# A change to a kernel

A Trainium2 kernel in raw Bass. Each change is traced through the code before it is run; then its result is given, and at the end why.

## The inputs

From the reference program:

~~~python
kernel_name = 'mk_cond_seq_d4_seqx_r4_44f69a'
~~~

The reference program's inputs, by name, type and shape:

~~~text
x: float32 [16, 256, 256]
cond_1024: float32 [16, 256]
L0_cond_wq: float32 [256, 256]
L0_cond_wk: float32 [64, 256]
L0_cond_wv: float32 [64, 256]
L0_cond_wo: float32 [256, 256]
L0_cond_w1: float32 [1024, 256]
L0_cond_b1: float32 [1024]
L0_cond_w2: float32 [256, 1024]
L0_cond_b2: float32 [256]
L0_cond_wc: float32 [1536, 256]
L0_cond_bc: float32 [1536]
L1_cond_Wqkv: float32 [256, 768]
L1_cond_Wproj: float32 [256, 256]
L1_cond_bproj: float32 [256]
L1_cond_W1: float32 [256, 1024]
L1_cond_b1: float32 [1024]
L1_cond_W2: float32 [1024, 256]
L1_cond_b2: float32 [256]
L1_cond_g1: float32 [256]
L1_cond_be1: float32 [256]
L1_cond_g2: float32 [256]
L1_cond_be2: float32 [256]
L1_cond_Wada: float32 [256, 1536]
L1_cond_bada: float32 [1536]
L2_cond_Wqkv: float32 [256, 768]
L2_cond_bqkv: float32 [768]
L2_cond_Wproj: float32 [256, 256]
L2_cond_bproj: float32 [256]
L2_cond_W1: float32 [256, 1024]
L2_cond_b1: float32 [1024]
L2_cond_W2: float32 [1024, 256]
L2_cond_b2: float32 [256]
L2_cond_Wt: float32 [256, 1536]
L2_cond_bt: float32 [1536]
L2_cond_g1: float32 [256]
L2_cond_be1: float32 [256]
L2_cond_g2: float32 [256]
L2_cond_be2: float32 [256]
L3_cond_g1: float32 [256]
L3_cond_g2: float32 [256]
L3_cond_w_qkv: float32 [256, 768]
L3_cond_b_qkv: float32 [768]
L3_cond_w_ao: float32 [256, 256]
L3_cond_b_ao: float32 [256]
L3_cond_w_fc: float32 [256, 2048]
L3_cond_b_fc: float32 [2048]
L3_cond_w_fo: float32 [1024, 256]
L3_cond_b_fo: float32 [256]
L3_cond_w_t1: float32 [256, 512]
L3_cond_b_t1: float32 [512]
L3_cond_w_t2: float32 [256, 1024]
L3_cond_b_t2: float32 [1024]
~~~

## The kernel

This version passes the check below. Parts that the changes do not touch are left out, as marked.

~~~python
import numpy as np
import concourse.bass as bass
from concourse import mybir
from contextlib import ExitStack
F32 = mybir.dt.float32
F32R = mybir.dt.float32r
BF16 = mybir.dt.bfloat16
ALU = mybir.AluOpType
ACT = mybir.ActivationFunctionType
AX = mybir.AxisListType
P = 128
NL = 4
NSEQ = 16
T = 256
D = 256
H = 16
HD = D // H
DFF = 1024
NT = T // P
KD = D // P
NJ = DFF // P
HB = H // 2
STK = 48
ROWS = 64
# ... lines 25 to 27 left out
NTILE = NL * NSEQ
SCALE = HD ** -0.5
MASKED = -1.0e30
EPS = (1e-5, 1e-5, 1e-5, float(np.finfo(np.float32).eps))
CAUSAL, ROPE = 1, 3
QKV_BIAS = (False, False, True, True)
WQ_COLS = (3 * D, 3 * D, 3 * D, 5 * D)
W1_COLS = (DFF, DFF, DFF, 2 * DFF)
V_SC1, V_SH1, V_SC2, V_SH2, V_G1, V_BE1, V_G2, V_BE2, V_BQ, V_BK, V_BV, V_BQR, V_BKR = range(0, 26, 2)
V_B1 = 26
V_T1 = 42
# ... lines 39 to 46 stand in the diff
SPLIT_AT = (12, 13)
def build(nc, a, out):
    ctx = ExitStack()
    with ctx:
        def sb(name, shape, dt=F32):
            return ctx.enter_context(nc.sbuf_tensor(name, shape, dt))
        def sem(name):
            return ctx.enter_context(nc.semaphore(name))
        X = sb("X", [P, NSEQ, NT, D])
        IDENT = sb("IDENT", [P, P])
        IDENTB = sb("IDENTB", [P, P], BF16)
        MASK = sb("MASK", [P, 2, NT, P], BF16)
        ROT = sb("ROT", [P, 2, T])
        VEC = sb("VEC", [P, NL, NVEC])
        COND = sb("COND", [P, NL, 8, NSEQ])
        HALF = sb("HALF", [P, NT])
        WQ = [[sb(f"WQ{p}{x}", [P, KD, max(WQ_COLS[p::2])], F32R) for x in "hl"] for p in range(2)]
        WO = [sb(f"WO{x}", [P, KD, D], F32R) for x in "hl"]
        XQ = sb("XQ", [P, NT, D])
        TOK = sb("TOK", [P, NT, D])
        ST1, ST2 = sb("ST1", [P, NT, 6]), sb("ST2", [P, NT, 6])
# ... lines 68 to 74 stand in the diff
        H2 = [sb(f"H2{x}", [P, KD, T], F32R) for x in "hl"]
        QHL = sb("QHL", [P, 2, KD, T], F32R)
        KHL = sb("KHL", [P, 2, KD, T], F32R)
        QS = sb("QS", [P, HB, T], F32R)
# ... lines 79 to 85 stand in the diff
        G = sb("G", [P, RING, T])
        GH = [sb(f"GH{x}", [P, RING, T], F32R) for x in "hl"]
        GA = sb("GA", [P, 2, D])
        GM = sb("GM", [P, 2, D])
        B = ctx.enter_context(nc.psum_tensor("B", [P, 8, 512], F32))
        def bank(n, parts=2):
            return B[:, n, :].rearrange("p (a b) -> p a b", a=parts)
        sp_x = [sem(f"sp_x{half}") for half in range(2)]
        sp_const, sp_cw, sp_gs = sem("sp_const"), [sem(f"sp_cw{l}") for l in range(NL)], sem("sp_gs")
        sp_raw = [sem(f"sp_raw{i}") for i in range(RAWS)]
        sp_ga, sp_gm, sp_out = (sem("sp_" + x) for x in ("ga", "gm", "out"))
        sp_stk, sp_mt = [[sem(f"sp_{x}{half}") for half in range(2)] for x in ("stk", "mt")]
        pe_h1, pe_q, pe_k, pe_v, pe_s, pe_mt, pe_st, pe_pv, pe_ot1, pe_ot2, pe_wo, pe_h2, pe_up, pe_dn = (
            sem("pe_" + x) for x in ("h1", "q", "k", "v", "s", "mt", "st", "pv", "ot1", "ot2", "wo", "h2", "up", "dn"))
        ac_h1, ac_v, ac_mt, ac_exp, ac_o, ac_ot, ac_h2, ac_g, ac_w = (
            sem("ac_" + x) for x in ("h1", "v", "mt", "exp", "o", "ot", "h2", "g", "w"))
        dv_st1, dv_mv1, dv_xn1, dv_st2, dv_mv2, dv_xn2, dv_h1, dv_h2, dv_qh, dv_q, dv_kh, dv_k = (
            sem("dv_" + x) for x in ("st1", "mv1", "xn1", "st2", "mv2", "xn2", "h1", "h2", "qh", "q", "kh", "k"))
        dv_max, dv_rz, dv_on, dv_ot, dv_wo, dv_dn, dv_gh, dv_g, dv_rot, dv_rot2 = (
            sem("dv_" + x) for x in ("max", "rz", "on", "ot", "wo", "dn", "gh", "g", "rot", "rot2"))
        po_t1, po_rs1, po_t2, po_rs2, po_h1, po_h2, po_gl, po_xb1, po_x1, po_xb2, po_x2, po_w, po_init = (
# ... lines 107 to 112 left out
        g_scr = nc.dram_tensor("gate_scratch", [NL - 1, NSEQ, 4, D], F32, kind="Internal").ap()
# ... lines 114 to 138 left out
        def load_raw(sp, ns):
            for n in ns:
                if n >= RAWS:
                    wait_low(sp, n - RAWS)
                l, what, k, c = order[n]
                src = a[f"w{what}{l}"].rearrange("(k p) n -> p k n", p=P)
                sp.dma_start(raw_view(n), src[:, k, c]).then_inc(sp_raw[n % RAWS], 16)
        def split_hi(ac, n):
            ac.wait_ge(sp_raw[n % RAWS], 16 * (n // RAWS + 1))
            nc.scalar.activation(hi_lo(n)[0], raw_view(n), ACT.Copy).then_inc(ac_w, 1)
        def split_lo(eng, tensor_tensor, s_lo, l, what):
            for n in numbers(l, what):
                eng.wait_ge(ac_w, n + 1)
                hi, lo = hi_lo(n)
                tensor_tensor(lo, raw_view(n), hi.bitcast(F32), ALU.subtract).then_inc(s_lo, 1)
        with ExitStack() as early:
            def esb(name, shape, dt=F32):
                return early.enter_context(nc.sbuf_tensor(name, shape, dt))
# ... lines 157 to 173 left out
            def _(sp):
                x_in = a["x"].rearrange("s (t p) d -> p s t d", p=P)
                sp.dma_start(CT[:], a["c_t"]).then_inc(sp_cw[0], 16)
                sp.dma_start(VEC[:], a["vec"]).then_inc(sp_cw[0], 16)
                for l in range(3):
                    sp.dma_start(CW[l][:], a[f"cw{l}"].rearrange("(k p) n -> p k n", p=P)).then_inc(sp_cw[l], 16)
                    sp.dma_start(RB[l], a["rows"][l].partition_broadcast(NSEQ)).then_inc(sp_cw[l], 16)
                    if l == 0:
                        sp.dma_start(X[:, 0:8], x_in[:, 0:8]).then_inc(sp_x[0], 16)
                sp.dma_start(CT1, a["cw_t1"].rearrange("(k p) n -> p k n", p=P)).then_inc(sp_cw[ROPE], 16)
                sp.dma_start(CT2, a["cw_t2"].rearrange("(k p) n -> p k n", p=P)).then_inc(sp_cw[ROPE], 16)
                load_raw(sp, numbers(0, "q") + numbers(0, "o"))
                sp.dma_start(IDENT[:], a["ident"]).then_inc(sp_const, 16)
                sp.dma_start(ROT[:], a["rot"]).then_inc(sp_const, 16)
                sp.dma_start(MASK[:], a["mask"]).then_inc(sp_const, 16)
                sp.dma_start(IDENTB[:], a["ident_b"]).then_inc(sp_const, 16)
                sp.wait_ge(vr, 6)
                sp.dma_start(g_scr.rearrange("l s r d -> s l r d"), GR).then_inc(sp_gs, 16)
                sp.wait_ge(pm, NL)
                sp.dma_start(X[:, 8:16], x_in[:, 8:16]).then_inc(sp_x[1], 16)
                sp.wait_ge(sp_gs, 16)
                sp.wait_ge(sp_x[0], 16)
                sp.wait_ge(sp_const, 64)
            @block.gpsimd
            def _(po):
                nc.gpsimd.memset(HALF[:], -0.5).then_inc(po_init, 1)
                nc.gpsimd.memset(QS[:].bitcast(F32), 0.0).then_inc(po_init, 1)
# ... lines 201 to 204 left out
                po.wait_ge(po_init, 4)
                nc.gpsimd.memset(V[:, :, :, HD:HD + 1], 1.0).then_inc(po_init, 1)
                po.wait_ge(po_init, 5)
            @block.scalar
            def _(ac):
                ac.wait_ge(sp_cw[0], 16 * 4)
# ... lines 211 to 213 left out
                ac.wait_ge(pt, 1)
                for k in range(KD):
                    nc.scalar.activation(SLU[:, k, :], t1tile[:, KD + k, :], ACT.Silu,
                                         bias=VEC[:, ROPE, V_T1 + KD + k:V_T1 + KD + k + 1]).then_inc(ct, 1)
# ... lines 218 to 248 left out
            def _(dv):
# ... lines 250 to 255 left out
                for l in range(NL):
                    if l == ROPE:
                        dv.wait_ge(ct, KD)
                        for k in range(KD):
                            nc.vector.scalar_tensor_tensor(Z3[:, k, :], t1tile[:, k, :], VEC[:, ROPE, V_T1 + k:V_T1 + k + 1],
                                                           SLU[:, k, :], ALU.add, ALU.mult).then_inc(vz, 1)
                    else:
# ... lines 263 to 267 left out
                        for r in range(2):
                            nc.vector.tensor_tensor(GR[:, l, 2 * r + 1, :], GR[:, l, 2 * r, :], RB[l][:, 2 * r + 1, :],
                                                    ALU.mult).then_inc(vr, 1)
# ... lines 271 to 286 left out
        class Step:
            def __init__(self, t, layer):
                fixed = isinstance(t, int)
                self.first = fixed and t == -2
                def stage(tile):
                    there = not fixed or 0 <= tile < NTILE
                    l = tile // NSEQ if fixed else layer
                    before = max(0, min(tile, NTILE)) if fixed else tile
# ... lines 295 to 316 left out
        def at_least(eng, s, value):
            if not isinstance(value, int) or value > 0:
                eng.wait_ge(s, value)
        def apart(eng):
            eng.nop(nofuse=True)
        def hidden_hi(eng, s, j):
            if s.lm == ROPE:
                eng.wait_ge(dv_gh, NJ * (s.m - NSEQ * ROPE) + j + 1)
            else:
                eng.wait_ge(ac_g, NJ * s.m + j + 1)
        def last_user(banks, h):
            return max((g for g in range(h) if banks[g] == banks[h]), default=None)
# ... lines 329 to 344 left out
        def _(pe):
# ... lines 346 to 357 left out
                pe.wait_ge(ac_w, n + 1)
                wait_low(pe, n)
            def body(s):
                def mask(transposed, n):
                    dst = B[:, n, :].rearrange("p (b c) -> p b c", b=4)[:, 0:4:3, :]
# ... lines 363 to 369 stand in the diff
                            pe.wait_ge(sp_stk[half], STACKED * (a_ + 1))
                    for h in (2 * p, 2 * p + 1):
# ... lines 372 to 382 stand in the diff
                            last = nc.tensor.matmul(bank(banks[h])[:, i, :], QS[b:b + STK, p, i * P:(i + 1) * P],
                                                    KS[b:b + STK, p, :], start=(i == 0 or s.la != CAUSAL),
                                                    stop=(s.la != CAUSAL), skip_group_check=(s.la == CAUSAL))
                            if s.la != CAUSAL and i == NT - 1:
                                last.then_inc(pe_s, 1)
                    if s.la == CAUSAL:
                        for h in (2 * p, 2 * p + 1):
                            mask(0, banks[h]).then_inc(pe_s, 1)
                def up(j):
                    m, dst = s.m, bank(3 - j % 2)
                    if j == 0:
                        weights(s.lm, "1")
                        pe.wait_ge(dv_h2, m + 1)
                        pe.wait_ge(po_h2, m + 1)
# ... lines 397 to 400 left out
                    elif s.lm == ROPE:
                        pe.wait_ge(dv_g, NJ * (m - NSEQ * ROPE) + j - 1)
                    else:
                        pe.wait_ge(ac_g, NJ * m + j - 1)
# ... lines 405 to 408 left out
                def down(j, tiles=range(NT)):
# ... lines 410 to 415 left out
                    pe.wait_ge(po_gl, NJ * m + j + 1)
# ... lines 417 to 421 left out
                    if i == NT - 1:
                        last.then_inc(pe_dn, 1)
# ... lines 424 to 436 left out
                def outputs_to_features():
                    pe.wait_ge(dv_on, 2 * s.r + 2)
                    to_features(bank(6), TOK).then_inc(pe_ot2, 1)
                def output_projection():
                    weights(s.lr, "o")
                    pe.wait_ge(ac_ot, s.r + 1)
                    pe.wait_ge(dv_ot, s.r + 1)
                    for i in range(NT):
                        for k in range(KD):
                            last = product(bank(0)[:, i, :], [x[:, k, i * P:(i + 1) * P] for x in H1],
                                           [w[:, k, :] for w in WO], k == 0, k == KD - 1)
                    last.then_inc(pe_wo, 1)
                def norm_1():
                    pe.wait_ge(dv_xn1, s.q + 1)
                    at_least(pe, dv_q, s.nq)
                    at_least(pe, dv_on, 2 * s.r_done)
# ... lines 453 to 458 stand in the diff
                scored = s.a is not None
                def query(f):
                    if s.q is None:
                        return
                    if f == 0:
                        weights(s.lq, "q")
                        pe.wait_ge(dv_h1, s.q + 1)
                        pe.wait_ge(po_h1, s.q + 1)
                        if rope:
                            at_least(pe, dv_wo, s.r_done)
# ... lines 469 to 471 left out
                    if f == KD - 1:
                        last.then_inc(pe_q, 1)
                def key(f):
                    if s.q is None:
                        return
                    if f == 0:
                        if s.m is not None:
                            if s.lm == ROPE:
                                pe.wait_ge(dv_g, NJ * (s.m - NSEQ * ROPE) + NJ)
                            else:
                                pe.wait_ge(ac_g, NJ * s.m + NJ)
# ... lines 483 to 485 left out
                    if rope:
                        last = project(bank(2)[:, f, :], cols(wq, 4 * D + f * P), H1)
                    if f == KD - 1:
                        last.then_inc(pe_k, 1)
                def values(i):
                    if s.q is None:
                        return
                    if rope and i == 0:
                        pe.wait_ge(dv_k, s.q + 1)
                    for k in range(KD):
                        last = product(bank(2)[:, i, :], [x[:, k, i * P:(i + 1) * P] for x in H1],
# ... lines 497 to 519 stand in the diff
                            at_least(pe, dv_k, s.q_done)
                    for k in range(NT):
                        for half in range(2):
                            h, b = 2 * p + half, ROWS * half
                            last = nc.tensor.matmul(bank(banks[h])[:, k, :], KS[b:b + ROWS, p, k * P:(k + 1) * P],
                                                    QS[b:b + ROWS, p, :], start=(k == 0 or s.la != CAUSAL),
                                                    stop=(s.la != CAUSAL), skip_group_check=(s.la == CAUSAL))
                            if s.la != CAUSAL and k == NT - 1:
                                last.then_inc(pe_st, 1)
                    if s.la == CAUSAL:
                        for h in (2 * p, 2 * p + 1):
                            mask(1, banks[h]).then_inc(pe_st, 1)
                def outputs(g):
                    a_ = s.a
# ... lines 534 to 540 stand in the diff
                        c = slice(k * P if s.la == CAUSAL else 0, T)
                        for j in range(4):
                            h = 4 * g + j
                            last = nc.tensor.matmul(bank(6 + g // 2)[32 * j:32 * j + 32, g % 2, c],
                                                    V[:, k, h, :], PR[:, h % PRING, k, c],
                                                    start=(k == 0), stop=(k == NT - 1))
# ... lines 547 to 576 left out
                down_if(4)
                scores_if(2)
                up_if(7)
                if s.q is not None:
                    norm_1()
                scores_if(3)
# ... lines 583 to 588 stand in the diff
                scores_if(6)
                key(0)
# ... lines 591 to 601 stand in the diff
                        if p >= 3 and p % 2 == 1 and p < HP - 1:
                            outputs((p - 3) // 2)
                        if rope and p in (5, 6):
                            values(p - 5)
                    for g in (2, 3):
                        outputs(g)
# ... lines 608 to 614 left out
        def _(ac):
            def table(function):
                nc.scalar.activation(SPARE[:], HALF[:, 0:1], function).then_inc(ac_table, 1)
            def cond(s, layer, sequence, c):
                return COND[:, layer, c, seq(sequence)]
            def body(s):
# ... lines 621 to 625 left out
                for j in range(NJ) if s.m is not None else ():
                    m = s.m
                    ac.wait_ge(pe_up, NJ * m + j + 1)
# ... lines 629 to 631 left out
                    if s.lm == ROPE:
                        nc.scalar.activation(G[:, j % RING, :], bank(3 - j % 2)[:, 1, :], ACT.Silu,
                                             bias=VEC[:, ROPE, V_B1 + NJ + j:V_B1 + NJ + j + 1]).then_inc(ac_g, 1)
                    else:
                        at_least(ac, pe_dn, NJ * m + j + 1 - RING)
                        for dst in (G, GH[0]):
                            last = nc.scalar.activation(dst[:, j % RING, :], bank(3 - j % 2)[:, 0, :], ACT.Gelu,
                                                        bias=VEC[:, s.lm, V_B1 + j:V_B1 + j + 1])
                        last.then_inc(ac_g, 1)
                    if j == 3 and s.r is not None:
                        outputs_hi(s)
                    if j == NJ - 1:
                        modulate(s, s.q, s.lq, s.sq, 0)
                if s.a is None:
# ... lines 646 to 656 stand in the diff
                        src = bank(ST_BANKS[s.lq == ROPE][h])
                        if s.la == CAUSAL:
                            for k in range(NT):
                                last = nc.scalar.activation(PR[:, h % PRING, k, k * P:T], src[:, k, k * P:T], ACT.Exp,
                                                            scale=SCALE)
# ... lines 662 to 667 stand in the diff
                            modulate(s, s.r, s.lr, s.sr, 1, (h - 2 * NORM2_AT - 3) // 2)
                        if h == 12:
                            evacuate(s, 0)
                    table(ACT.Silu if s.table_m == ROPE else ACT.Gelu)
                    evacuate(s, 1)
                if s.q is not None:
                    ac.wait_ge(pe_v, s.q + 1)
                    at_least(ac, pe_pv, 4 * s.a_done)
                    nc.scalar.activation(V[:, :, :, 0:HD], B[:, 2, :].rearrange("p (i h d) -> p i h d", i=NT, h=H),
                                         ACT.Copy).then_inc(ac_v, 1)
                for n in splits:
                    split_hi(ac, n)
            def outputs_hi(s):
                ac.wait_ge(pe_ot2, s.r + 1)
# ... lines 682 to 688 left out
                last.then_inc(ac_ot, 1)
            def evacuate(s, half):
                ac.wait_ge(pe_pv, 4 * s.a + 2 * half + 2)
                at_least(ac, pe_ot1, 2 * s.r_done)
                nc.scalar.activation(OR[:, 2 * half:2 * half + 2, :], bank(6 + half), ACT.Copy).then_inc(ac_o, 1)
            def modulate(s, tile, layer, sequence, second, only=None):
# ... lines 695 to 704 left out
                ac.wait_ge(s_pe, tile + 1)
# ... lines 706 to 712 left out
        def _(dv):
            def statistics(x, st, mv, s_st, s_mv, n):
                for i in range(NT):
                    last = nc.vector.bn_stats(st[:, i, :], x[i])
                last.then_inc(s_st, 1)
                dv.wait_ge(s_st, n + 1)
                apart(dv)
                for i in range(NT):
                    last = nc.vector.bn_aggr(mv[:, i, :], st[:, i, :])
                last.then_inc(s_mv, 1)
            def normalise(dst, x, mv, rs, s_xn, rms):
                for i in range(NT):
                    if rms:
                        last = nc.vector.tensor_scalar(dst[:, i, :], x[i], rs[:, i:i + 1], None, ALU.mult)
                    else:
                        last = nc.vector.tensor_scalar(dst[:, i, :], x[i], mv[:, i, 0:1], rs[:, i:i + 1],
                                                       ALU.subtract, ALU.mult)
                last.then_inc(s_xn, 1)
            def tokens(sequence):
# ... lines 732 to 741 stand in the diff
                                                           op=ALU.max, axis=AX.X, negate=True)
                    else:
                        last = nc.vector.tensor_reduce(NEGM[:, :, c], src, op=ALU.max, axis=AX.X, negate=True)
                    last.then_inc(dv_max, 1)
                def hidden(j):
                    m = s.m
                    if s.lm == ROPE:
                        dv.wait_ge(ac_g, NJ * m + j + 1)
                        nc.vector.scalar_tensor_tensor(G[:, j % RING, :], bank(3 - j % 2)[:, 0, :],
                                                       VEC[:, ROPE, V_B1 + j:V_B1 + j + 1], G[:, j % RING, :],
                                                       ALU.add, ALU.mult).then_inc(dv_g, 1)
                        dv.wait_ge(dv_g, NJ * (m - NSEQ * ROPE) + j + 1)
                        at_least(dv, pe_dn, NJ * m + j + 1 - RING)
                        nc.vector.tensor_copy(GH[0][:, j % RING, :], G[:, j % RING, :]).then_inc(dv_gh, 1)
                def maxima(p):
                    if s.a is not None:
                        maximum(2 * p)
                        maximum(2 * p + 1)
                def split_1():
                    if s.q is None:
                        return
                    dv.wait_ge(ac_h1, s.q + 1)
                    at_least(dv, pe_v, s.nq)
# ... lines 765 to 771 stand in the diff
                        nc.vector.reciprocal(RZ[:, i, :], heads[:, :, HD]).then_inc(dv_rz, 1)
                        dv.wait_ge(dv_rz, 2 * s.r + i + 1)
                        nc.vector.tensor_tensor(TOK[:, i, :].rearrange("p (h d) -> p h d", h=H), heads[:, :, 0:HD],
                                                RZ[:, i, :].unsqueeze(2).to_broadcast([P, H, HD]),
                                                ALU.mult).then_inc(dv_on, 1)
                def outputs_lo():
                    dv.wait_ge(ac_ot, s.r + 1)
                    if QKV_BIAS[s.lr]:
# ... lines 780 to 785 left out
                    last.then_inc(dv_ot, 1)
                for j in range(NJ):
                    if s.m is not None:
                        hidden(j)
                    if s.r is not None:
                        if j == 1:
                            normalised_outputs()
                        if j == 3:
                            outputs_lo()
                        if j == 4:
                            dv.wait_ge(pe_wo, s.r + 1)
                            multiply(s, bank(0), GA, sp_ga, s.r, s.lr).then_inc(dv_wo, 1)
# ... lines 798 to 839 stand in the diff
                    split_lo(dv, nc.vector.tensor_tensor, dv_w, s.conv_12, "1")
            def multiply(s, src, rows, s_rows, n, layer):
                if layer == ROPE:
                    return nc.vector.tensor_copy(TOK[:], src)
                dv.wait_ge(s_rows, 16 * (n + 1))
                return nc.vector.tensor_tensor(TOK[:], src, rows[:, 0:1, :].to_broadcast([P, NT, D]), ALU.mult)
            def split_qk(s, s_pe, dst, nbank, nswap, vb, vbr, s_hi, s_lo, which):
                dv.wait_ge(s_pe, s.q + 1)
                for half in range(2):
                    at_least(dv, sp_stk[half], STACKED * s.nq)
                if s.lq == ROPE:
                    if s.m is not None:
                        dv.wait_ge(po_gl, NJ * s.m_done)
                    if which == 1:
                        dv.wait_ge(dv_q, s.q + 1)
                    r = s.q - NSEQ * ROPE
                    for c, nb, b in ((0, nbank, vb), (1, nswap, vbr)):
                        for f in range(KD):
                            last = nc.vector.scalar_tensor_tensor(G[:, 2 * c + f, :], bank(nb)[:, f, :],
                                                                  VEC[:, ROPE, b + f:b + f + 1], ROT[:, c, :],
                                                                  ALU.add, ALU.mult)
                    last.then_inc(dv_rot, 1)
                    dv.wait_ge(dv_rot, 2 * r + which + 1)
                    nc.vector.tensor_tensor(G[:, 0:2, :], G[:, 0:2, :], G[:, 2:4, :], ALU.add).then_inc(dv_rot2, 1)
                    dv.wait_ge(dv_rot2, 2 * r + which + 1)
                    nc.vector.tensor_copy(dst[:, 0], G[:, 0:2, :]).then_inc(s_hi, 1)
                    dv.wait_ge(s_hi, s.q + 1)
                    nc.vector.tensor_tensor(dst[:, 1], G[:, 0:2, :], dst[:, 0].bitcast(F32), ALU.subtract).then_inc(s_lo, 1)
                elif QKV_BIAS[s.lq]:
                    for f in range(KD):
                        last = nc.vector.tensor_scalar(dst[:, 0, f, :], bank(nbank)[:, f, :],
                                                       VEC[:, s.lq, vb + f:vb + f + 1], None, ALU.add)
                    last.then_inc(s_hi, 1)
                    dv.wait_ge(s_hi, s.q + 1)
                    for f in range(KD):
                        last = nc.vector.scalar_tensor_tensor(dst[:, 1, f, :], bank(nbank)[:, f, :],
                                                              VEC[:, s.lq, vb + f:vb + f + 1],
                                                              dst[:, 0, f, :].bitcast(F32), ALU.add, ALU.subtract)
                    last.then_inc(s_lo, 1)
                else:
                    nc.vector.tensor_copy(dst[:, 0], bank(nbank)).then_inc(s_hi, 1)
                    dv.wait_ge(s_hi, s.q + 1)
                    nc.vector.tensor_tensor(dst[:, 1], bank(nbank), dst[:, 0].bitcast(F32), ALU.subtract).then_inc(s_lo, 1)
# ... lines 883 to 903 stand in the diff
                return X[:, seq(sequence), :, :].rearrange("p a t d -> p (a t) d")
            def residual_1(s):
                x = x_of(s.sr)
                po.wait_ge(dv_xn1, s.r + 1)
                po.wait_ge(sp_ga, 16 * (s.r + 1))
                apart(po)
                nc.gpsimd.tensor_tensor(x, x, GA[:, 1:2, :].to_broadcast([P, NT, D]), ALU.add).then_inc(po_xb1, 1)
                po.wait_ge(po_xb1, s.r + 1)
                po.wait_ge(dv_wo, s.r + 1)
                apart(po)
                nc.gpsimd.tensor_tensor(x, x, TOK[:], ALU.add).then_inc(po_x1, 1)
            def body(s):
                for j in range(NJ):
                    if s.m is not None:
                        hidden_hi(po, s, j)
                        nc.gpsimd.tensor_tensor(GH[1][:, j % RING, :], G[:, j % RING, :], GH[0][:, j % RING, :].bitcast(F32),
                                                ALU.subtract).then_inc(po_gl, 1)
# ... lines 921 to 931 stand in the diff
                    po.wait_ge(sp_gm, 16 * (m + 1))
                    apart(po)
                    nc.gpsimd.tensor_tensor(xm, xm, GM[:, 1:2, :].to_broadcast([P, NT, D]), ALU.add).then_inc(po_xb2, 1)
                    po.wait_ge(po_xb2, m + 1)
# ... lines 936 to 943 stand in the diff
                    split_lo(po, nc.gpsimd.tensor_tensor, po_w, s.conv_12, "2")
            def low_1(s):
                if s.q is None:
                    return
                po.wait_ge(dv_h1, s.q + 1)
                nc.gpsimd.tensor_tensor(H1[1][:], HF[:], H1[0][:].bitcast(F32), ALU.subtract).then_inc(po_h1, 1)
            steps(po, body)
        @block.sync
        def _(sp):
            def hold(s, value):
                at_least(sp, s, value)
                apart(sp)
            def rows(dst, layer, sequence, half):
                if layer == ROPE:
                    return dst[:], a["rows_last"][half].partition_broadcast(P)
                src = g_scr[layer, seq(sequence), 2 * half:2 * half + 2, :].rearrange("a r d -> (a r) d")
                return dst[:], src.partition_broadcast(P)
            def store(s, tile, sequence):
                hold(po_x2, tile + 1)
                o = out[seq(sequence), :, :].rearrange("a (t p) d -> p (a t) d", p=P)
                sp.dma_start(o, X[:, seq(sequence), :, :].rearrange("p a t d -> p (a t) d")).then_inc(sp_out, 16)
            def body(s):
                if s.r is not None:
                    hold(dv_wo, s.nr)
                    hold(po_xb1, s.nr)
                    sp.dma_start(*rows(GA, s.lr, s.sr, 0)).then_inc(sp_ga, 16)
                if s.m is not None:
                    hold(dv_dn, s.nm)
                    hold(po_xb2, s.nm)
                    sp.dma_start(*rows(GM, s.lm, s.sm, 1)).then_inc(sp_gm, 16)
# ... lines 974 to 984 stand in the diff
                    hold(pe_dn, NJ * NSEQ * s.conv_12)
                load_raw(sp, loads[:RAWS])
                if s.q is not None:
                    for half in range(2):
                        hold(sp_stk[half], STACKED * s.nq)
                    for s_dv, src, dst, ranks in ((dv_q, QHL, QS, (0, 1, 0)), (dv_k, KHL, KS, (0, 0, 1))):
                        hold(s_dv, s.q + 1)
                        if s.a is not None and dst is QS:
                            hold(pe_st, H * (s.a + 1))
                        for half in range(2):
                            for r, x in enumerate(ranks):
                                row = ROWS * half + HD * r
                                sp.dma_start(dst[row:row + HD, :, :].bitcast(F32),
                                             src[:, x, half, :].bitcast(F32)).then_inc(sp_stk[half], 16)
# ... lines 999 to 1001 left out
            sp.wait_ge(sp_out, 16 * NSEQ)
def lay_out(i):
# ... lines 1004 to 1012 left out
        return np.repeat(w.T.reshape(D, 4, 1, HD), rep, axis=2).reshape(D, D)
# ... lines 1014 to 1063 left out
    row, col = np.arange(P)[:, None], np.arange(P)[None, :]
# ... lines 1065 to 1078 left out
~~~

## The check

Each version is built for the chip and then run in the instruction-level simulator with its race detector on. The run must end, and the outputs must be finite and agree with the reference within bounds. A version can fail by a data race, a semaphore race, a deadlock, NaN or inf, wrong values, a read of memory that it has not written, or a refusal by the build. The simulator fills memory that was never written with NaN and refuses most reads of bytes that still belong to an earlier tile.

## Change 1, to the kernel above

~~~diff
--- before.py
+++ after.py
@@ -39,8 +39,9 @@
 NVEC = 46
 C_S1, C_B1, C_S2, C_B2 = 0, 2, 4, 6
 HP = H // 2
-S_BANKS = ((4, 5) * 3 + (0, 6) + (4, 5) + (0, 6) + (4, 5) * 2, (4, 5) * HP)
-ST_BANKS = ((4, 5, 1, 3) * 4, (4, 5) * 3 + (1, 3) + (4, 5, 1, 3) * 2)
+HQ = H // 4
+S_BANKS = (4, 5) * HP
+ST_BANKS = ((0, 7) + (4, 5, 1, 3) * 3 + (4, 5), (4, 5) * 3 + (1, 3) + (4, 5, 1, 3) * 2)
 NORM2_AT = 4
 CHUNK = 512
 RAWS = 2
@@ -68,7 +69,7 @@
         SPARE = sb("SPARE", [P, 1])
         MV1, MV2 = sb("MV1", [P, NT, 2]), sb("MV2", [P, NT, 2])
         RS1, RS2 = sb("RS1", [P, NT]), sb("RS2", [P, NT])
-        TV = sb("TV", [P, NT])
+        TV1, TV2 = sb("TV1", [P, NT]), sb("TV2", [P, NT])
         RAW = [sb(f"RAW{i}", [P, CHUNK]) for i in range(RAWS)]
         HF = sb("HF", [P, KD, T])
         H1 = [sb(f"H1{x}", [P, KD, T], F32R) for x in "hl"]
@@ -79,7 +80,7 @@
         KS = sb("KS", [P, HB, T], F32R)
         V = sb("V", [P, NT, H, 32])
         NEGM = sb("NEGM", [P, NT, H])
-        MT = sb("MT", [H, T], F32R)
+        MT = sb("MT", [HB, 2, T], F32R)
         PR = sb("PR", [P, PRING, NT, T])
         OR = sb("OR", [P, 4, T])
         RZ = sb("RZ", [P, NT, H])
@@ -363,7 +364,7 @@
                     return nc.tensor.matmul(dst, IDENTB[:], MASK[:, transposed], start=False, stop=True,
                                             skip_group_check=True)
                 def score_pair(p):
-                    a_, banks = s.a, S_BANKS[rope]
+                    a_, banks = s.a, S_BANKS
                     if p == 0:
                         at_least(pe, ac_exp, H * s.na)
                         for half in range(2):
@@ -372,11 +373,6 @@
                         before = last_user(banks, h)
                         if before is not None:
                             pe.wait_ge(dv_max, H * a_ + before + 1)
-                        elif banks[h] == 0:
-                            at_least(pe, dv_wo, s.r_done)
-                        elif banks[h] == 6:
-                            at_least(pe, dv_ot, s.r_done)
-                            at_least(pe, ac_ot, s.r_done)
                     for i in range(NT):
                         for half in range(2):
                             h, b = 2 * p + half, ROWS * half
@@ -453,6 +449,8 @@
                     to_features(bank(1), XQ).then_inc(pe_h1, 1)
                 def norm_2():
                     at_least(pe, dv_q, s.q_done)
+                    if s.a is not None and not rope:
+                        pe.wait_ge(ac_exp, H * s.a + 1)
                     pe.wait_ge(dv_xn2, s.r + 1)
                     to_features(bank(0), TOK).then_inc(pe_h2, 1)
                 wq, rope = WQ[s.lq % 2], s.lq == ROPE
@@ -497,23 +495,27 @@
                                        [w[:, k, 2 * D:3 * D] for w in wq], k == 0, k == KD - 1)
                     if i == NT - 1:
                         last.then_inc(pe_v, 1)
-                def maxima_to_rows():
-                    a_ = s.a
-                    pe.wait_ge(dv_max, H * a_ + H)
-                    at_least(pe, ac_ot, s.r_done)
-                    at_least(pe, dv_ot, s.r_done)
+                def maxima_to_rows(part):
+                    pe.wait_ge(dv_max, H * s.a + HB * (part + 1))
+                    if part == 0:
+                        at_least(pe, ac_ot, s.r_done)
+                        at_least(pe, dv_ot, s.r_done)
                     for i in range(NT):
-                        last = nc.tensor.transpose(B[0:H, 6, i * P:(i + 1) * P], NEGM[:, i, :], IDENT[:])
+                        last = nc.tensor.transpose(B[0:HB, 6, part * T + i * P:part * T + (i + 1) * P],
+                                                   NEGM[:, i, HB * part:HB * part + HB], IDENT[:])
                     last.then_inc(pe_mt, 1)
                 def transposed_pair(p):
                     a_, banks = s.a, ST_BANKS[rope]
-                    if p == 0:
-                        for half in range(2):
-                            pe.wait_ge(sp_mt[half], 16 * (a_ + 1))
+                    if p % HQ == 0:
+                        pe.wait_ge(sp_mt[p // HQ], 32 * (a_ + 1))
                     for h in (2 * p, 2 * p + 1):
                         before = last_user(banks, h)
                         if before is not None:
                             pe.wait_ge(ac_exp, H * a_ + before + 1)
+                        elif banks[h] == 0:
+                            at_least(pe, dv_wo, s.r_done)
+                        elif banks[h] == 7:
+                            at_least(pe, dv_dn, s.m_done)
                         elif banks[h] == 1:
                             at_least(pe, dv_q, s.q_done)
                         elif banks[h] == 3:
@@ -534,7 +536,7 @@
                     pe.wait_ge(ac_exp, H * a_ + 4 * g + 4)
                     if g == 0:
                         pe.wait_ge(ac_v, a_ + 1)
-                        pe.wait_ge(ac_mt, a_ + 1)
+                        pe.wait_ge(ac_mt, 2 * (a_ + 1))
                     if g == 2:
                         at_least(pe, dv_dn, s.m_done)
                     for k in range(NT):
@@ -583,6 +585,8 @@
                 down_if(5, 6)
                 scores_if(4)
                 down_if(7)
+                if scored:
+                    maxima_to_rows(0)
                 query(0)
                 scores_if(5)
                 query(1)
@@ -591,11 +595,12 @@
                 scores_if(7)
                 key(1)
                 if s.a is not None:
-                    maxima_to_rows()
                     if not rope:
+                        transposed_pair(0)
                         values(0)
                         values(1)
-                    for p in range(HP):
+                    maxima_to_rows(1)
+                    for p in range(0 if rope else 1, HP):
                         transposed_pair(p)
                         if p == NORM2_AT and s.r is not None:
                             norm_2()
@@ -646,11 +651,13 @@
                     modulate(s, s.r, s.lr, s.sr, 1)
                 if s.a is not None:
                     a_ = s.a
-                    ac.wait_ge(pe_mt, a_ + 1)
-                    for half in range(2):
-                        at_least(ac, sp_mt[half], 16 * s.na)
-                    nc.scalar.activation(MT[:], B[0:H, 6, 0:T], ACT.Copy).then_inc(ac_mt, 1)
+                    def rows_of_maxima(part):
+                        ac.wait_ge(pe_mt, 2 * a_ + part + 1)
+                        at_least(ac, sp_mt[part], 32 * s.na)
+                        nc.scalar.activation(MT[:, part, :], B[0:HB, 6, part * T:part * T + T],
+                                             ACT.Copy).then_inc(ac_mt, 1)
                     table(ACT.Exp)
+                    rows_of_maxima(0)
                     for h in range(H):
                         ac.wait_ge(pe_st, H * a_ + h + 1)
                         at_least(ac, pe_pv, 4 * a_ + h // 4 - 1)
@@ -662,6 +669,8 @@
                         else:
                             last = nc.scalar.activation(PR[:, h % PRING, :, :], src, ACT.Exp, scale=SCALE)
                         last.then_inc(ac_exp, 1)
+                        if h == 1:
+                            rows_of_maxima(1)
                         if h in SPLIT_AT and splits:
                             split_hi(ac, splits.pop(0))
                         if h in (2 * NORM2_AT + 3, 2 * NORM2_AT + 5):
@@ -732,10 +741,10 @@
                 return [X[:, seq(sequence), i, :] for i in range(NT)]
             def body(s):
                 def maximum(h):
-                    a_, src, c = s.a, bank(S_BANKS[s.lq == ROPE][h]), HB * (h % 2) + h // 2
+                    a_, src, c = s.a, bank(S_BANKS[h]), HB * (h // HB) + HQ * (h % 2) + h // 2 % HQ
                     dv.wait_ge(pe_s, H * a_ + h + 1)
                     if h == 0:
-                        at_least(dv, pe_mt, s.na)
+                        at_least(dv, pe_mt, 2 * s.na)
                     if s.la == CAUSAL:
                         for i in range(NT):
                             last = nc.vector.tensor_reduce(NEGM[:, i, c:c + 1], src[:, i, 0:(i + 1) * P],
@@ -765,7 +774,7 @@
                     at_least(dv, pe_wo, s.r_done)
                     nc.vector.tensor_copy(H1[0][:], HF[:]).then_inc(dv_h1, 1)
                 def normalised_outputs():
-                    at_least(dv, po_x2, s.nm)
+                    at_least(dv, pe_h2, s.nr)
                     for i in range(NT):
                         dv.wait_ge(pe_ot1, 2 * s.r + i + 1)
                         heads = B[:, i, :].rearrange("p (h c) -> p h c", h=H)
@@ -798,42 +807,57 @@
                     if j >= 4:
                         maxima(j - 4)
                 split_1()
-                for p in range(4, HP):
-                    maxima(p)
+                maxima(4)
+                maxima(5)
+                if s.m is not None:
+                    dv.wait_ge(pe_dn, NJ * s.m + NJ)
+                    at_least(dv, po_x1, s.r_done)
+                    multiply(s, bank(7), GM, sp_gm, s.m, s.lm).then_inc(dv_dn, 1)
+                maxima(6)
                 def statistics_2():
                     if s.r is not None:
                         dv.wait_ge(po_x1, s.r + 1)
                         statistics(tokens(s.sr), ST2, MV2, dv_st2, dv_mv2, s.r)
-                if s.lq == ROPE:
-                    statistics_2()
-                if s.q is not None:
-                    split_qk(s, pe_q, QHL, 1, 0, V_BQ, V_BQR, dv_qh, dv_q, 0)
-                if s.lq != ROPE:
+                def statistics_1():
+                    if s.n is not None:
+                        if isinstance(s.n, int) and s.n == 4:
+                            dv.wait_ge(sp_x[1], 16)
+                        if s.ln > 0:
+                            dv.wait_ge(po_x2, s.n - (NSEQ - 1))
+                        statistics(tokens(s.sn), ST1, MV1, dv_st1, dv_mv1, s.n)
+                def normalise_2():
+                    if s.r is not None:
+                        dv.wait_ge(po_rs2, s.r + 1)
+                        at_least(dv, po_x2, s.m_done)
+                        normalise(TOK, tokens(s.sr), MV2, RS2, dv_xn2, s.lr == ROPE)
+                def split_q():
+                    if s.q is not None:
+                        split_qk(s, pe_q, QHL, 1, 0, V_BQ, V_BQR, dv_qh, dv_q, 0)
+                def split_k():
                     if s.q is not None:
                         split_qk(s, pe_k, KHL, 3, 2, V_BK, V_BKR, dv_kh, dv_k, 1)
+                if s.lq == ROPE:
+                    maxima(7)
                     statistics_2()
-                if s.r is not None:
-                    dv.wait_ge(po_rs2, s.r + 1)
-                    normalise(TOK, tokens(s.sr), MV2, RS2, dv_xn2, s.lr == ROPE)
-                if s.lq == ROPE and s.q is not None:
-                    split_qk(s, pe_k, KHL, 3, 2, V_BK, V_BKR, dv_kh, dv_k, 1)
+                    split_q()
+                    statistics_1()
+                    normalise_2()
+                    split_k()
+                else:
+                    split_q()
+                    maxima(7)
+                    split_k()
+                    statistics_2()
+                    statistics_1()
+                    normalise_2()
+                if s.n is not None:
+                    dv.wait_ge(po_rs1, s.n + 1)
+                    at_least(dv, pe_h1, s.q_done)
+                    normalise(XQ, tokens(s.sn), MV1, RS1, dv_xn1, s.ln == ROPE)
                 if s.r is not None:
                     dv.wait_ge(ac_h2, s.r + 1)
                     at_least(dv, pe_up, NJ * s.m_done)
                     nc.vector.tensor_copy(H2[0][:], HF[:]).then_inc(dv_h2, 1)
-                if s.m is not None:
-                    dv.wait_ge(pe_dn, NJ * s.m + NJ)
-                    at_least(dv, pe_h2, s.r_done)
-                    multiply(s, bank(7), GM, sp_gm, s.m, s.lm).then_inc(dv_dn, 1)
-                if s.n is not None:
-                    if isinstance(s.n, int) and s.n == 4:
-                        dv.wait_ge(sp_x[1], 16)
-                    if s.ln > 0:
-                        dv.wait_ge(po_x2, s.n - (NSEQ - 1))
-                    statistics(tokens(s.sn), ST1, MV1, dv_st1, dv_mv1, s.n)
-                    dv.wait_ge(po_rs1, s.n + 1)
-                    at_least(dv, pe_h1, s.q_done)
-                    normalise(XQ, tokens(s.sn), MV1, RS1, dv_xn1, s.ln == ROPE)
                 if s.conv_q is not None:
                     split_lo(dv, nc.vector.tensor_tensor, dv_w, s.conv_q, "q")
                 if s.conv_12 is not None:
@@ -883,21 +907,21 @@
             steps(dv, body)
         @block.gpsimd
         def _(po):
-            def rstd(mv, rs, s_mv, s_t, s_rs, n, layer):
+            def rstd(mv, rs, tv, s_mv, s_t, s_rs, n, layer):
                 po.wait_ge(s_mv, n + 1)
                 if layer == ROPE:
-                    nc.gpsimd.tensor_tensor(TV[:], mv[:, :, 0], mv[:, :, 0], ALU.mult).then_inc(s_t, 1)
+                    nc.gpsimd.tensor_tensor(tv[:], mv[:, :, 0], mv[:, :, 0], ALU.mult).then_inc(s_t, 1)
                     po.wait_ge(s_t, n + 2 * (n - NSEQ * ROPE) + 1)
-                    nc.gpsimd.tensor_tensor(TV[:], TV[:], mv[:, :, 1], ALU.add).then_inc(s_t, 1)
+                    nc.gpsimd.tensor_tensor(tv[:], tv[:], mv[:, :, 1], ALU.add).then_inc(s_t, 1)
                     po.wait_ge(s_t, n + 2 * (n - NSEQ * ROPE) + 2)
                     apart(po)
-                    nc.gpsimd.tensor_scalar(TV[:], TV[:], EPS[layer], None, ALU.add).then_inc(s_t, 1)
+                    nc.gpsimd.tensor_scalar(tv[:], tv[:], EPS[layer], None, ALU.add).then_inc(s_t, 1)
                     po.wait_ge(s_t, n + 2 * (n - NSEQ * ROPE) + 3)
                 else:
                     apart(po)
-                    nc.gpsimd.tensor_scalar(TV[:], mv[:, :, 1], EPS[layer], None, ALU.add).then_inc(s_t, 1)
+                    nc.gpsimd.tensor_scalar(tv[:], mv[:, :, 1], EPS[layer], None, ALU.add).then_inc(s_t, 1)
                     po.wait_ge(s_t, n + 1)
-                nc.gpsimd.tensor_tensor(rs[:], TV[:], HALF[:], ALU.pow).then_inc(s_rs, 1)
+                nc.gpsimd.tensor_tensor(rs[:], tv[:], HALF[:], ALU.pow).then_inc(s_rs, 1)
             def bias_rows(layer, n):
                 return not (layer == 0 and n == 0)
             def x_of(sequence):
@@ -921,11 +945,6 @@
                     if j == 5 and s.r is not None:
                         residual_1(s)
                 low_1(s)
-                if s.r is not None:
-                    rstd(MV2, RS2, dv_mv2, po_t2, po_rs2, s.r, s.lr)
-                    po.wait_ge(ac_h2, s.r + 1)
-                    po.wait_ge(dv_h2, s.r + 1)
-                    nc.gpsimd.tensor_tensor(H2[1][:], HF[:], H2[0][:].bitcast(F32), ALU.subtract).then_inc(po_h2, 1)
                 if s.m is not None:
                     m, xm = s.m, x_of(s.sm)
                     po.wait_ge(dv_xn2, m + 1)
@@ -936,8 +955,14 @@
                     po.wait_ge(dv_dn, m + 1)
                     apart(po)
                     nc.gpsimd.tensor_tensor(xm, xm, TOK[:], ALU.add).then_inc(po_x2, 1)
+                if s.r is not None:
+                    rstd(MV2, RS2, TV2, dv_mv2, po_t2, po_rs2, s.r, s.lr)
                 if s.n is not None:
-                    rstd(MV1, RS1, dv_mv1, po_t1, po_rs1, s.n, s.ln)
+                    rstd(MV1, RS1, TV1, dv_mv1, po_t1, po_rs1, s.n, s.ln)
+                if s.r is not None:
+                    po.wait_ge(ac_h2, s.r + 1)
+                    po.wait_ge(dv_h2, s.r + 1)
+                    nc.gpsimd.tensor_tensor(H2[1][:], HF[:], H2[0][:].bitcast(F32), ALU.subtract).then_inc(po_h2, 1)
                 if s.conv_o is not None:
                     split_lo(po, nc.gpsimd.tensor_tensor, po_w, s.conv_o, "o")
                 if s.conv_12 is not None:
@@ -974,11 +999,12 @@
                     if s.lm == ROPE and not (isinstance(s.m, int) and s.m == NSEQ * ROPE):
                         store(s, s.m - 1, s.sm - 1)
                 if s.a is not None:
-                    hold(ac_mt, s.a + 1)
-                    for half in range(2):
-                        row = ROWS * half + STK
-                        sp.dma_start(QS[row:row + 1, :, :].bitcast(F32),
-                                     MT[HB * half:HB * half + HB, :].bitcast(F32)).then_inc(sp_mt[half], 16)
+                    for part in range(2):
+                        hold(ac_mt, 2 * s.a + part + 1)
+                        for half in range(2):
+                            row = ROWS * half + STK
+                            sp.dma_start(QS[row:row + 1, HQ * part:HQ * part + HQ, :].bitcast(F32),
+                                         MT[HQ * half:HQ * half + HQ, part, :].bitcast(F32)).then_inc(sp_mt[part], 16)
                 loads = s.new_weights(numbers)
                 if s.conv_12:
                     hold(pe_up, NJ * NSEQ * s.conv_12)
~~~

### Trace

1. Hunks in order.
- Constants: `HQ = 4`; `S_BANKS` is banks 4/5 only; non-rope `ST_BANKS` puts heads 0, 1 in banks 0, 7.
- `TV` becomes `TV1`, `TV2`; `MT` becomes `[8, 2, 256]`.
- `score_pair`: waits for banks 0 and 6 removed.
- `norm_2`: waits `ac_exp >= H*a+1` when not rope.
- `maxima_to_rows(part)`: bank 6, `pe_mt` twice per tile; `transposed_pair` waits `sp_mt[p // HQ] >= 32*(a+1)`, `dv_wo` (bank 0), `dv_dn` (bank 7).
- `outputs`: `ac_mt >= 2*(a+1)`.
- PE order: part 0 after `down_if(7)`; non-rope pair 0, values, part 1.
- ACT: `rows_of_maxima(0)` before the exps, `(1)` after h = 1.
- DVE: new `NEGM` column, `pe_mt` doubled, `normalised_outputs` waits `pe_h2` in place of `po_x2`, tail reordered.
- Pool: `po_x2` add before both `rstd`, H2 low part last.
- SP: four `MT` to `QS` DMAs.

2. Index map. `c = 8*(h//8) + 4*(h%2) + h//2 % 4`: h=0→0, 1→4, 2→1, 7→7, 8→8, 9→12, 15→15, a permutation. Part 0 transposes columns 0..7 (heads 0..7), waited by `dv_max >= 16a+8`; part 1 by 16a+16. `MT[4*half + r, part]` holds head 8·part+2r+half and lands in `QS[64*half+48, 4*part+r]`, pair p = 4·part+r, head 2p+half. The two agree. Transpose output `[8,128]` fp32 at column at most 511 fits bank 6. Both DMA sides are 4×256 elements.

3. Counts. `sp_mt[part]` gains 2×16 per tile: 32(a+1) needs both DMAs, and the next tile's are issued after `ac_mt`, which follows `sp_mt[part] >= 32*s.na`. `pe_mt` and `ac_mt` gain 2 per tile: a=0 gives waits 1, 2; a=63 gives 127, 128. `outputs(0)` waits 2(a+1); `maximum(0)` waits 2·na. All reachable.

4. Bank 6 conflict? PE part 1 writes bank 6 columns 256..511 while ACT part 0 reads 0..255; the Trainium skill, PSUM page, says disjoint columns of one bank and quadrant still collide.
- Non-rope: `transposed_pair(0)` precedes part 1 and waits `sp_mt[0]`, which follows `hold(ac_mt, 2a+1)`. Ordered.
- Rope: the loop starts at p=0 after `maxima_to_rows(1)`, so that wait comes too late. Between parts 0 and 1 PE waits, among others, `dv_h1`, `po_h1`, `dv_wo`, `dv_max`, `ac_g >= NJ*m+NJ` or `dv_g`. None of these counts `ac_mt`.

5. Does a chain through ACT order it? ACT order per step: gelu loop, `modulate(s.q, 0)` (`ac_h1`), `table(Exp)`, `rows_of_maxima(0)`, exps. `ac_h1` and `ac_g` both precede the copy. `dv_max >= 16a+16` comes from `maxima(7)`; before it DVE waits `ac_h1`, `pe_dn`, `po_x1`, `sp_gm`, `pe_s`. `sp_gm` is issued in SP's body before `hold(ac_mt, …)`. `scores_if(7)`, which raises `pe_s` for pair 7, itself adds only the wait for `dv_max` of pair 6. In the rope branch `maxima(7)` precedes `split_q`. No increment that follows this tile's ACT copy reaches PE before part 1. First case: q=48 (`lq == ROPE`), a=47: ACT waits `pe_mt >= 95`, reads `B[0:8,6,0:256]`; PE waits `dv_max >= 768` and writes `B[0:8,6,256:512]` unordered. Lines of `query` and `key` (469–471, 483–485) are left out; they hold projections and, in `key`, waits on `ac_v` and `dv_k` that count earlier tiles. Bytes are disjoint, bank and quadrant 0 are shared: an unordered same-bank pair in every rope step.

6. ACT part 1 read against other PE writes of bank 6. It waits `pe_mt >= 2a+2`; `outputs(0)` waits `ac_mt >= 2a+2`. Part 0 against the previous `evacuate` of bank 6: `ac_ot >= r_done` is this step's `outputs_hi`, later in ACT order and behind `pe_ot2`; closed by that wait.

7. Deadlock, non-rope. PE pair 0 needs `sp_mt[0]` ← `ac_mt` ← `pe_mt` part 0 (issued earlier), ACT past `modulate`, needing `pe_h1` (earlier). `dv_dn` needs `pe_dn` (issued at `down_if(7)`), `po_x1`, and DVE past `maxima(5)`; `scores_if(5)` precedes pair 0. DVE `split_q` needs `pe_q`, `maxima(7)` needs `scores_if(7)`, `split_k` needs `key(1)`; all precede pair 0. ACT after h=1 waits `pe_mt` part 1; PE reaches it after `values` and `dv_max` 16. SP's part-1 hold precedes `load_raw` and the stack DMAs; `query(0)` weights come from earlier steps' loads. Pool: `low_1` → `po_x2` (needs `dv_dn`) → `rstd` MV2 → `rstd` MV1 → H2. DVE: both statistics, then `normalise_2` (`po_rs2`, `po_x2`), XQ (`po_rs1`), H2. `norm_2` needs `dv_xn2`, then `ac_h2`. No cycle. Rope: `split_k` after `normalise_2`; pair 3 needs `dv_k`, which needs `pe_k` only. `statistics_1` waits `po_x2 >= n-15`, an older tile. No cycle either.

8. Banks 0 and 7, non-rope. Head 0 writes bank 0 after `dv_wo` (WO read done). `norm_2` then overwrites bank 0; `ac_exp >= 16a+1` covers the exp read. Head 1 writes bank 7 after `dv_dn`; `outputs(2)` overwrites after `ac_exp >= 16a+12`. New tuple: heads 2,3 in 4,5 with no earlier user; they follow part 1's `dv_max` 16, which frees the score banks. Head 4 (bank 1) waits `dv_q`, head 5 (bank 3) `dv_k`. In rope, pair 0 in 4,5 also follows part 1.

9. TOK. Order now: `normalised_outputs` write → PE read (`pe_ot2`) → `dv_wo` write → Pool `po_x1` read → `dv_dn` write (waits `po_x1`) → Pool `po_x2` read → `normalise_2` (waits `po_x2 >= m_done`) → `norm_2` read → next `normalised_outputs` waits `pe_h2 >= nr`. Each reader is covered.

10. QS row 48/112 DMA, part 0, while scores 5–7 still run: those read `QS[b:b+STK]`, rows 0..47 and 64..111, disjoint. Previous transposed reads are covered by `ac_exp >= H*na` before `score_pair(0)`, upstream of `pe_mt`. Pair 0 reads `QS[:, 0]` only; part 1 writes columns 4..7, waited at p=4. `NEGM` part 0 read overlaps in time with writes of columns 8..15 only.

11. XQ write waits `pe_h1`; HF is read by `low_1` before `dv_dn`-dependent `po_x2` → `dv_xn2` → `pe_h2` → ACT's second `modulate`, and the last step's H2 low read precedes `po_gl` and `po_h2` waits on PE. `TV1`/`TV2` are each written before read; the split removes the back-to-back reuse. SBUF growth is about 1 KiB for `MT` per partition; the total cannot be formed from the printed lines.

12. Weighing. Counts, indices and TOK handover close; no cycle appears. The one open item is step 5: in rope steps, from a=47 on, the part-1 transpose into bank 6 has no ordering with ACT's copy out of bank 6, on every schedule. It is a bank conflict, not a byte overlap, and in time ACT's copy probably finishes well before; whether it is flagged depends on bank-level tracking. The forecast is a PSUM bank race, with a pass as the real alternative.

Verdict before the run: it fails with a data race (chance of passing: 45 in 100).

### Result

The version failed with a data race.

~~~text
PsumBankConflict: PSUM bank conflict (core 0): PE WRITE(B) and the earlier Activation READ(B) both use PSUM bank 6, partitions 0-31, and nothing orders them: the earlier instruction is Activation instruction #2410 and engine PE is only synchronized with Activation instructions through #2408.
Prior Instruction I-11593 : ACT Activation wait:S[sp_mt0]>=1504 out=[dt.float32r@MT_set:[[512, 8], [1, 256]]] in=[dt.float32@B_set+3072:[[4096, 8], [1, 256]], 0, 1, 0] func=ActivationFunctionType.Copy  update:S[ac_mt]++1
Current Instruction I-6187 :  PE Matmult wait:S[dv_max]>=768 out=[dt.float32@B_set+3328:[[4096, 8], [1, 128]]] in=[dt.float32@IDENT_set:[[128, 128], [1, 128]], dt.float32@NEGM_set+8:[[32, 128], [1, 8]]] start_tensor_calc=True stop_tensor_calc=True is_transpose=True tile_size=(128, 32) tile_position=(0, 0) 
~~~

## Trying a fix

Step 5 found this fault. Activation #2410 is `rows_of_maxima(0)` at a=47, waiting `sp_mt0` >= 1504 = 32*47; PE, waiting `dv_max` >= 768 = 16*47+16, writes part 1 into bank 6. Part 1 itself must wait for `ac_mt` >= 2a+1; the non-rope path already has that order.

~~~diff
--- before.py
+++ after.py
@@ -498,4 +498,6 @@
                 def maxima_to_rows(part):
                     pe.wait_ge(dv_max, H * s.a + HB * (part + 1))
+                    if part == 1:
+                        pe.wait_ge(ac_mt, 2 * s.a + 1)
                     if part == 0:
                         at_least(pe, ac_ot, s.r_done)
~~~

At a=47 PE waits for `ac_mt` >= 95, which the part-0 copy itself supplies, so part 1 follows the read of bank 6. That copy needs only part 0 and earlier ACT work, never part 1, so no cycle is expected. In non-rope steps the wait is already implied. `outputs(0)` covers the part-1 copy. The remaining risk is a fault in the reordered tail or behind left-out lines that the first message hid. Chance of passing: 82 in 100.

The patched version passed the check.

The pass confirms that the new wait orders part 1's write after part 0's copy and that the run ends with agreeing outputs; the patched version was not run on a chip. It cures the fault, giving up in rope steps the freedom to issue part 1 during that copy. The forecast's "needs only part 0 and earlier ACT work" is incomplete: the copy also waits on `sp_mt[0]`, raised by the previous tile's DMAs.

## Why change 1 failed

The rule comes from the Trainium skill, PSUM page: two engines may not access one bank and 32-partition quadrant at once, even on disjoint columns. Before the change one copy followed both transposes, and `outputs(0)` waited on `ac_mt` before rewriting bank 6.

On a chip, an overlap in time raises `PSUM_COLLISION` and can give the reader wrong data; whether these two overlap there is not run.

The trace in hindsight. Step 7 is false where it says that with rope `dv_k` "needs `pe_k` only", but `split_qk` also waits on `sp_stk`, `po_gl` and `dv_q`, and it follows `normalise_2`, which waits on `po_rs2` and `po_x2`. The patched version keeps this order and ends, so no cycle results. Steps 4 and 5 decided it, by separating the rope order from the non-rope order. Step 4's list omits the waits of `weights(s.lq, "q")`, likely on `ac_w`; the message shows they do not reach the copy, PE being synchronized only through #2408. The result settles step 12's doubt, "whether it is flagged depends on bank-level tracking": disjoint columns are flagged. Its remark that the copy "probably finishes well before" was a guess, not run. Step 5's q = 48, and the `r_done`, `m_done`, `nr` readings of steps 6 to 9, rested on left-out lines of `Step`.

To carry over. When a PSUM write-then-copy is split into parts that share a bank and quadrant, check that each later PE write is ordered after the earlier part's copy, by a wait on its semaphore or through a chain of waits from it, in every branch of the issue order. Disjoint columns do not make the pair safe.
